# A change to a kernel

A Trainium2 kernel in Tile for eight cores. Each change is traced through the code before it is run; then its result is given, and at the end why.

## The inputs

From the reference program:

~~~python
kernel_name = 'mk_decoder_postln_d1_seqx_r2_f0848a'
~~~

The reference program's inputs, by name, type and shape, before any split over the cores:

~~~text
x: bfloat16 [16, 256, 2048]
ctx_4096: bfloat16 [16, 256, 2048]
L0_attn_bv_q: bfloat16 [4, 512]
L0_attn_bv_k: bfloat16 [4, 512]
L0_attn_bv_v: bfloat16 [4, 512]
L0_xattn_Wq: bfloat16 [512, 256]
L0_xattn_Wk: bfloat16 [512, 256]
L0_xattn_Wv: bfloat16 [512, 256]
L0_xattn_Wo: bfloat16 [256, 512]
L0_xattn_bo: bfloat16 [256]
L0_xattn_g: bfloat16 [1, 256, 1]
L0_ffn_router_w: bfloat16 [4, 2048]
L0_ffn_A: bfloat16 [4, 16, 2048]
L0_ffn_B: bfloat16 [4, 2048, 16]
~~~

## The kernel

This version passes the check below.

~~~python
import random
from concourse import mybir, bass
from concourse.masks import make_identity
from concourse.libnrt import PhysicalAddress, get_dma_mask_from_physical, logical_to_physical_core_id
BF = mybir.dt.bfloat16
F32 = mybir.dt.float32
A = mybir.AluOpType
AF = mybir.ActivationFunctionType
AX = mybir.AxisListType
ET = mybir.EngineType
NB = 2
T = 256
D = 2048
H = 4
EPS = 1e-5
BANKS = 8
def input_shard_spec():
    c8 = ("core_a", "core_b", "hbm")
    return {"x": (c8, None, None), "ctx_4096": (c8, None, None)}
def _phys(logical):
    return logical_to_physical_core_id(logical, 0, trn_type="TRN2")
class Obj:
    def __init__(self, plan, name, alloc=None, slot=None, t=None):
        self.name, self.alloc, self.t = name, alloc, t
        self.writer, self.readers, self.touch = {}, {}, set()
        self.base = set()
        self.psum = False
        if slot is not None:
            prev = plan.slots.get(slot)
            if prev is not None:
                self.prev = prev
                self.base = prev.touch
            plan.slots[slot] = self
class Plan:
    def __init__(self):
        self.ops, self.slots = [], {}
    def op(self, forms, r=(), w=(), alloc=(), after=(), lat=0.0):
        i = len(self.ops)
        deps = set(after)
        def norm(x):
            return x if isinstance(x, tuple) else (x, None)
        for x in r:
            o, p = norm(x)
            for k in (list(o.writer) if p is None else [p, None]):
                if k in o.writer:
                    deps.add(o.writer[k])
            deps |= o.base
            o.readers.setdefault(p, set()).add(i)
            o.touch.add(i)
        for x in w:
            o, p = norm(x)
            deps |= o.base
            for k in (set(o.writer) | set(o.readers) if p is None else {p, None}):
                if k in o.writer:
                    deps.add(o.writer[k])
                deps |= o.readers.get(k, set())
            if p is None:
                o.writer, o.readers = {None: i}, {}
            else:
                o.writer[p] = i
                o.readers[p] = set()
            o.touch.add(i)
        deps.discard(i)
        self.ops.append(dict(i=i, forms=forms, deps=deps, alloc=list(alloc), lat=lat, objs=[norm(x)[0] for x in list(r) + list(w)]))
        return i
    def prepare(self):
        ops = self.ops
        n = len(ops)
        self.succ = [[] for _ in range(n)]
        for o in ops:
            for d in o["deps"]:
                self.succ[d].append(o["i"])
        self.rank0 = [0.0] * n
        for i in range(n - 1, -1, -1):
            o = ops[i]
            self.rank0[i] = min(f[1] for f in o["forms"]) + o["lat"] + max((self.rank0[s] + 0.17 for s in self.succ[i]), default=0.0)
        self.gate = [set() for _ in range(n)]
        for o in ops:
            for p in o["alloc"]:
                for s in self.succ[o["i"]]:
                    if any(q is p for q in ops[s]["objs"]):
                        self.gate[o["i"]] |= {d for d in ops[s]["deps"] if d != o["i"] and not any(q is p for q in ops[d]["objs"])}
        self.uses = {}
        for o in ops:
            o["banked"] = list({id(x): x for x in o["objs"] if x.psum}.values())
            for p in o["banked"]:
                self.uses[id(p)] = self.uses.get(id(p), 0) + 1
    def forward(self, prio, delta=0.1):
        ops, succ, gate = self.ops, self.succ, self.gate
        n = len(ops)
        placed = [False] * n
        left = [len(o["deps"]) for o in ops]
        gleft = [len(g) for g in gate]
        gsucc = [[] for _ in range(n)]
        for i, g in enumerate(gate):
            for d in g:
                gsucc[d].append(i)
        uses = dict(self.uses)
        est = [None] * n
        def arm(i):
            est[i] = []
            for f in ops[i]["forms"]:
                rt = 0.0
                for d in ops[i]["deps"]:
                    t = done[d] + (0.12 if eng_of[d] == f[0] else 0.2)
                    if t > rt:
                        rt = t
                est[i].append((rt, f))
        done, start = [0.0] * n, [0.0] * n
        eng_of = [None] * n
        free = {f[0]: 0.0 for o in ops for f in o["forms"]}
        banks = [0.0] * BANKS
        held, where = {}, {}
        last = {}
        order = []
        ready = {i for i in range(n) if left[i] == 0}
        for i in ready:
            arm(i)
        while ready:
            cands = []
            m = 1e9
            two = sorted(t for t in banks if t is not None)
            for i in ready:
                na = len(ops[i]["alloc"])
                if na > len(two) or gleft[i]:
                    continue
                bt = two[na - 1] if na else 0.0
                bs, be, bf = 0.0, 1e9, None
                for rt, f in est[i]:
                    st = max(rt, bt, free[f[0]])
                    if st + f[1] < be:
                        bs, be, bf = st, st + f[1], f
                cands.append((bs, i, bf))
                if bs < m:
                    m = bs
            if not cands:
                return None
            st, i, f = max((c for c in cands if c[0] <= m + delta), key=lambda c: (prio[c[1]], -c[1]))
            o = ops[i]
            ready.discard(i)
            placed[i] = True
            free[f[0]] = st + f[1]
            start[i] = st
            done[i] = st + f[1] + o["lat"]
            eng_of[i] = f[0]
            for p in o["alloc"]:
                b = min((x for x in range(BANKS) if banks[x] is not None and banks[x] <= st), key=lambda x: -banks[x])
                banks[b] = None
                held[id(p)] = b
                where[id(p)] = (p, b)
            for p in o["banked"]:
                k = id(p)
                uses[k] -= 1
                last[k] = max(last.get(k, 0.0), done[i])
                if uses[k] == 0:
                    banks[held[k]] = last[k] + 0.2
            order.append((i, f))
            for s in gsucc[i]:
                gleft[s] -= 1
            for s in succ[i]:
                left[s] -= 1
                if left[s] == 0:
                    ready.add(s)
                    arm(s)
        if len(order) != n:
            return None
        return dict(finish=max(done), order=order, start=start, done=done, eng=eng_of, where=where)
    def backward(self, fw):
        ops, succ = self.ops, self.succ
        n = len(ops)
        cost = [0.0] * n
        for i, f in fw["order"]:
            cost[i] = f[1]
        left = [len(succ[i]) for i in range(n)]
        eng = fw["eng"]
        free = {}
        late = [0.0] * n
        ready = {i: 0.0 for i in range(n) if left[i] == 0}
        while ready:
            m = min(max(t + ops[i]["lat"], free.get(eng[i], 0.0)) for i, t in ready.items())
            i = max((i for i, t in ready.items() if max(t + ops[i]["lat"], free.get(eng[i], 0.0)) <= m + 0.1), key=lambda i: fw["done"][i])
            t = max(ready.pop(i) + ops[i]["lat"], free.get(eng[i], 0.0))
            late[i] = t + cost[i]
            free[eng[i]] = late[i]
            for d in ops[i]["deps"]:
                left[d] -= 1
                if left[d] == 0:
                    ready[d] = max(late[s] + (0.12 if eng[s] == eng[d] else 0.2) for s in succ[d])
        return late
    def schedule(self, tries=300):
        self.prepare()
        n = len(self.ops)
        rng = random.Random(7)
        best, bp, log = None, self.rank0, []
        for k in range(tries):
            if k and k % 2 == 0:
                late = self.backward(best)
                w = rng.choice((0.0, 0.3, 0.6))
                prio = [w * a + (1 - w) * b for a, b in zip(bp, late)]
            else:
                prio = list(bp)
            if k > 1:
                amp = rng.choice((0.3, 1.0, 3.0))
                q = rng.choice((0.05, 0.3, 1.0))
                prio = [a + (rng.gauss(0, amp) if rng.random() < q else 0.0) for a in prio]
            fw = self.forward(prio, rng.choice((0.05, 0.1, 0.25)))
            if fw is None:
                continue
            log.append(fw["finish"])
            if best is None or fw["finish"] <= best["finish"]:
                best, bp = fw, prio
        for p, b in best["where"].values():
            p.bank = b
        self.best, self.log = best, log
        self.finish = best["finish"]
        return best["order"]
def kernel(tc, ins, outs):
    nc = tc.nc
    V, S, G, PE, SP = nc.vector, nc.scalar, nc.gpsimd, nc.tensor, nc.sync
    x, ctx, out = ins["x"], ins["ctx_4096"], outs[0]
    rsd = [nc.dram_tensor(f"rsd{k}", [8, 1024], BF) for k in range(4)]
    rx = [nc.dram_tensor(f"rx{k}", [7, 128, D], BF) for k in range(4)]
    with (
        tc.tile_pool(name="const", bufs=1) as cp,
        tc.tile_pool(name="main", bufs=1) as up,
        tc.tile_pool(name="psum", bufs=1, space=bass.MemoryType.PSUM) as pp,
        tc.collective(replica_groups=[list(range(8))], shared_outs=[r[:] for r in rx], sems=4) as cc,
    ):
        plan = Plan()
        op = plan.op
        def sb(name, shape, dtype=BF, slot=None):
            tag = slot or name
            return Obj(plan, name, lambda: up.tile(list(shape), dtype, name=name, tag=tag, bufs=1), slot)
        def ps(name, n=512, dtype=F32):
            o = Obj(plan, name)
            o.psum = True
            o.alloc = lambda: pp.tile([128, n], dtype, name=name, tag=f"bank{o.bank}", bufs=1)
            return o
        def psb(name):
            return ps(name, 1024, BF)
        def have(t, name):
            return Obj(plan, name, t=t)
        def pe(cost, fn, **k):
            return op([("PE", cost, fn)], **k)
        def dve(cost, fn, **k):
            return op([("DVE", cost, fn)], **k)
        def act(cost, fn, **k):
            return op([("ACT", cost, fn)], **k)
        def pool(cost, fn, **k):
            return op([("POOL", cost, fn)], **k)
        def evac(ca, cd, fn, **k):
            return op([("ACT", ca, lambda: fn(S.copy)), ("DVE", cd, lambda: fn(V.tensor_copy))], **k)
        def load(cost, fn, w):
            return op([("LOAD", cost, fn)], w=w, lat=2.9)
        xs = [sb(f"x{b}", (128, 2, D), slot=f"xin{b}") for b in range(NB)]
        cs = [sb(f"ctx{b}", (128, 2, D), slot=f"cin{b}") for b in range(NB)]
        raw0 = sb("raw0", (128, 4096), slot="eqA")
        raw1 = sb("raw1", (128, 4096), slot="eqB")
        bvr = sb("bvr", (48, 128))
        sgn = sb("sgn", (128, D))
        bog = sb("bog", (128, 2, 2))
        def v4(o, lo, a):
            return o.t[:, lo:lo + 1024].rearrange("p (a c) -> p a c", a=a)
        def wk_raw(): return v4(raw0, 0, 4)
        def wq_raw(): return v4(raw0, 1024, 4)
        def wo_raw(): return v4(raw0, 2048, 2)
        def wv(): return v4(raw0, 3072, 4)
        def ld_in(o, src, i):
            return lambda: SP.dma_start(out=o.t[:, :, i * 1024:i * 1024 + 1024],
                                        in_=src.rearrange("(a p) d -> p a d", p=128)[:, :, i * 1024:i * 1024 + 1024])
        def ld_bv():
            for i, nm in enumerate(("q", "k", "v")):
                S.dma_start(out=bvr.t[16 * i:16 * i + 16, :],
                            in_=ins[f"L0_attn_bv_{nm}"].rearrange("h (a p) -> (h a) p", p=128))
        def ld_w(dst, nm):
            return lambda: SP.dma_start(out=dst(), in_=ins[nm].rearrange("(a p) c -> p a c", p=128))
        def ld_small():
            with nc.allow_non_contiguous_dma(reason="two 256-element vectors"):
                SP.dma_start(out=bog.t[:, 0, :], in_=ins["L0_xattn_bo"].rearrange("(a p) -> p a", p=128))
                SP.dma_start(out=bog.t[:, 1, :], in_=ins["L0_xattn_g"].rearrange("o (a p) u -> p (o a u)", p=128))
        def ld_a():
            SP.dma_start(out=raw1.t[0:64, 0:D], in_=ins["L0_ffn_A"].rearrange("e r f -> (e r) f"))
            SP.dma_start(out=raw1.t[64:68, 0:D], in_=ins["L0_ffn_router_w"][:, :])
        def ld_b():
            SP.dma_start(out=raw1.t[:, D:D + 1024].rearrange("p (e l r) -> p e l r", e=4, l=16),
                         in_=ins["L0_ffn_B"].rearrange("e (p l) r -> p e l r", l=16))
        op([("LDACT", 0.1, ld_bv)], w=[bvr], lat=6.6)
        first = [
            load(1.6, ld_in(xs[0], x[0], 0), [(xs[0], 0)]),
            load(1.6, ld_in(xs[0], x[0], 1), [(xs[0], 1)]),
            load(0.8, ld_w(wk_raw, "L0_xattn_Wk"), [(raw0, "wk")]),
            load(1.6, ld_in(cs[0], ctx[0], 0), [(cs[0], 0)]),
            load(1.6, ld_in(cs[0], ctx[0], 1), [(cs[0], 1)]),
            load(1.6, lambda: SP.dma_start(out=sgn.t[:], in_=ins["L0_attn_bv_v"].rearrange("h d -> (h d)").partition_broadcast(128)), [sgn]),
            load(0.8, ld_w(wq_raw, "L0_xattn_Wq"), [(raw0, "wq")]),
            load(0.8, ld_w(wv, "L0_xattn_Wv"), [(raw0, "wv")]),
            load(0.8, ld_w(wo_raw, "L0_xattn_Wo"), [(raw0, "wo")]),
            load(1.6, ld_in(xs[1], x[1], 0), [(xs[1], 0)]),
            load(1.6, ld_in(xs[1], x[1], 1), [(xs[1], 1)]),
            load(1.6, ld_in(cs[1], ctx[1], 0), [(cs[1], 0)]),
            load(1.6, ld_in(cs[1], ctx[1], 1), [(cs[1], 1)]),
            load(1.0, ld_a, [(raw1, "a")]),
            load(1.0, ld_b, [(raw1, "b")]),
            load(0.3, ld_small, [bog]),
        ]
        loads = list(plan.ops)
        ident = cp.tile([128, 128], BF, name="ident")
        ones = cp.tile([128, 128], BF, name="ones")
        mask = cp.tile([128, 384], BF, name="mask")
        blk = cp.tile([128, 2], BF, name="blk")
        mhalf = cp.tile([128, 1], F32, name="mhalf")
        tri = cp.tile([128, 4, 4], F32, name="tri")
        def constants():
            V.memset(ones[:], 1.0)
            make_identity(nc, ident[:])
            V.memset(mhalf[:], -0.5)
            V.memset(mask[:], 1.0)
            for c0 in (0, 256):
                G.affine_select(out=mask[:, c0:c0 + 128], in_=mask[:, c0:c0 + 128], compare_op=A.is_ge, fill=0.0,
                                base=0, pattern=[[1, 128]], channel_multiplier=-1)
            V.memset(blk[:], 0.0)
            V.memset(blk[0:64, 0:1], 1.0)
            V.memset(blk[64:128, 1:2], 1.0)
            V.memset(tri[:], 0.0)
            for e in range(1, 4):
                V.memset(tri[:, e, 0:e], 1.0)
        warm = ps("warm", 128)
        def warmup():
            for i in range(36):
                PE.matmul(warm.t[:], lhsT=ones[:], rhs=ones[:], start=True, stop=True)
        pe(4.0, warmup, w=[warm], alloc=[warm])
        bvT = sb("bvT", (128, 48)); babs = sb("babs", (128, 48)); bsg = sb("bsg", (128, 48), F32)
        wsg = sb("wsg", (128, 16), F32); alpha = sb("alpha", (128, 12), F32)
        ch = sb("ch", (128, 4), F32); av = sb("av", (128, 4), F32)
        tbv = psb("t_bv"); tal = ps("t_al", 48)
        pe(0.06, lambda: PE.transpose(tbv.t[:, 0:48], bvr.t[:], ident[0:48, 0:48]), r=[bvr], w=[tbv], alloc=[tbv])
        dve(0.1, lambda: V.tensor_copy(bvT.t[:], tbv.t[:, 0:48]), r=[tbv], w=[bvT])
        act(0.2, lambda: S.activation(babs.t[:], bvT.t[:], AF.Abs), r=[bvT], w=[babs])
        def f_bsg():
            V.tensor_scalar(bsg.t[:], bvT.t[:], 0.0, 2.0, A.is_ge, A.mult)
            V.tensor_scalar(bsg.t[:], bsg.t[:], -1.0, None, A.add)
            V.tensor_mul(wsg.t[:], bsg.t[:, 0:16], bsg.t[:, 16:32])
        dve(0.5, f_bsg, r=[bvT], w=[bsg, wsg])
        pe(0.06, lambda: PE.matmul(tal.t[:], lhsT=ones[:], rhs=babs.t[:], start=True, stop=True), r=[babs], w=[tal], alloc=[tal])
        def f_al():
            V.reduce_sum(alpha.t[:], tal.t[:].rearrange("p (g a) -> p g a", a=4), axis=AX.X)
            V.scalar_tensor_tensor(ch.t[:], alpha.t[:, 0:4], 2.0 * (512 ** -0.5) / (512.0 * 512.0), alpha.t[:, 4:8], A.mult, A.mult)
            V.tensor_scalar(av.t[:], alpha.t[:, 8:12], 0.5 / 512.0, None, A.mult)
        dve(0.5, f_al, r=[tal], w=[alpha, ch, av])
        def f_sgn():
            V.tensor_scalar(sgn.t[:], sgn.t[:], 0.0, 2.0, A.is_ge, A.mult)
            V.tensor_scalar(sgn.t[:], sgn.t[:], -1.0, None, A.add)
        dve(1.3, f_sgn, r=[sgn], w=[sgn])
        wkT = sb("wkT", (128, 2, 512)); wqT = sb("wqT", (128, 2, 512)); woT = sb("woT", (128, 4, 256))
        def wtr(name, dst, srcs, part):
            p = psb(name)
            def tr():
                for i, s_ in enumerate(srcs()):
                    PE.transpose(p.t[:, i * 128:i * 128 + 128], s_, ident[:])
            pe(0.54, tr, r=[(raw0, part)], w=[p], alloc=[p])
            evac(0.95, 0.62, lambda cpy: cpy(dst.t[:].rearrange("p a b -> p (a b)"), p.t[:]), r=[p], w=[dst])
        pT = sb("pT", (128, 2, 8, 256))
        def load_wk():
            wtr("t_wk", wkT, lambda: [wk_raw()[:, o, c * 128:c * 128 + 128] for c in range(2) for o in range(4)], "wk")
        def load_wq():
            wtr("t_wq", wqT, lambda: [wq_raw()[:, o, c * 128:c * 128 + 128] for c in range(2) for o in range(4)], "wq")
        def load_p():
            wtr("t_wo", woT, lambda: [wo_raw()[:, o, a * 128:a * 128 + 128] for a in range(4) for o in range(2)], "wo")
            for hp in range(4):
                q2 = [ps(f"pp{hp}{i}") for i in range(2)]
                def mm(hp=hp, q2=q2):
                    for ct in range(2):
                        for i in range(2):
                            PE.matmul(q2[i].t[:, ct * 256:ct * 256 + 256], lhsT=wv()[64 * i:64 * i + 64, hp, ct * 128:ct * 128 + 128],
                                      rhs=woT.t[64 * i:64 * i + 64, hp, :], start=True, stop=True, tile_position=(64 * i, 0))
                pe(0.4, mm, r=[(raw0, "wv"), woT], w=q2, alloc=q2)
                for i in range(2):
                    evac(0.5, 0.65, lambda cpy, hp=hp, i=i, q2=q2: cpy(pT.t[:, :, 2 * hp + i, :], q2[i].t[:].rearrange("p (c o) -> p c o", c=2)),
                         r=[q2[i]], w=[(pT, 2 * hp + i)])
        asum = sb("asum", (128, 68), F32)
        aT = sb("aT", (128, 16, 68)); bT = sb("bT", (64, D))
        def b_lm(): return raw1.t[:, D + 1024:2 * D].rearrange("p (l e r) -> p l e r", l=16, e=4)
        def load_ffn():
            for half in range(2):
                p = psb(f"t_a{half}")
                def tr(half=half, p=p):
                    for i in range(8):
                        f = half * 8 + i
                        PE.transpose(p.t[:, i * 68:(i + 1) * 68], raw1.t[0:68, f * 128:f * 128 + 128], ident[0:68, 0:68])
                pe(0.4, tr, r=[(raw1, "a")], w=[p], alloc=[p])
                evac(0.55, 0.38, lambda cpy, half=half, p=p: cpy(aT.t[:, half * 8:half * 8 + 8, :].rearrange("p a b -> p (a b)"), p.t[:, 0:544]),
                     r=[p], w=[(aT, half)])
            ap = ps("asum", 68)
            def asm():
                for f in range(16):
                    PE.matmul(ap.t[:], lhsT=ones[:], rhs=aT.t[:, f, :], start=(f == 0), stop=(f == 15))
            pe(0.7, asm, r=[aT], w=[ap], alloc=[ap])
            dve(0.15, lambda: V.tensor_copy(asum.t[:], ap.t[:]), r=[ap], w=[asum])
            pool(1.0, lambda: G.tensor_copy(b_lm().rearrange("p l e r -> p e l r"), raw1.t[:, D:D + 1024].rearrange("p (e l r) -> p e l r", e=4, l=16)),
                 r=[(raw1, "b")], w=[(raw1, "lm")])
            for half in range(2):
                p = psb(f"t_b{half}")
                def tr(half=half, p=p):
                    for i in range(8):
                        PE.transpose(p.t[0:64, i * 128:i * 128 + 128], b_lm()[:, half * 8 + i].rearrange("p e r -> p (e r)"), ident[:])
                pe(0.54, tr, r=[(raw1, "lm")], w=[p], alloc=[p])
                dve(1.15, lambda half=half, p=p: V.tensor_copy(bT.t[:].rearrange("k (p l) -> k l p", l=16)[:, half * 8:half * 8 + 8, :],
                                                               p.t[0:64, :].rearrange("k (l p) -> k l p", p=128)),
                    r=[p], w=[(bT, half)])
        bo = sb("bo", (128, 2), F32); g16 = sb("g16", (128, 2), F32)
        def f_bog():
            V.tensor_copy(bo.t[:], bog.t[:, 0, :])
            V.tensor_scalar(g16.t[:], bog.t[:, 1, :], 16.0, None, A.mult)
        dve(0.2, f_bog, r=[bog], w=[bo, g16])
        junk = sb("junk", (128, 512))
        class Norm:
            def __init__(self, name, pre, key):
                self.name, self.pre, self.key = name, pre, key
                self.sums = sb(name + "_s", (128, 4), F32)
                self.ssq = sb(name + "_q", (128, 4), F32)
            def square(self, i):
                act(0.58, lambda: S.activation(junk.t[:], self.pre()[:, i * 512:i * 512 + 512], AF.Square, accum_out=self.ssq.t[:, i:i + 1]),
                    r=[self.key(i)], w=[(self.ssq, i), (junk, self.name + str(i))])
            def stats(self, eps=None):
                self.st = sb(self.name + "_st", (128, 5), F32)
                scr = sb(self.name + "_scr", (128, 8), F32)
                st = self.st
                def a():
                    V.tensor_scalar(scr.t[:, 0:4], self.sums.t[:], -1.0 / D, 0.0, A.mult, A.add, accum_out=st.t[:, 0:1])
                    V.tensor_scalar(st.t[:, 1:2], st.t[:, 0:1], -1.0, None, A.mult)
                dve(0.3, a, r=[self.sums], w=[(scr, 0), (st, 0)])
                def b():
                    V.tensor_scalar(scr.t[:, 4:8], self.ssq.t[:], 1.0 / D, 0.0, A.mult, A.add, accum_out=st.t[:, 2:3])
                    V.scalar_tensor_tensor(st.t[:, 3:4], st.t[:, 0:1], st.t[:, 1:2], st.t[:, 2:3], A.mult, A.add)
                    V.tensor_scalar(st.t[:, 3:4], st.t[:, 3:4], 0.0, EPS if eps is None else eps.t[:], A.max, A.add)
                dve(0.55, b, r=[self.ssq, (st, 0)] + ([] if eps is None else [eps]), w=[(scr, 1), (st, 1)])
                pool(0.55, lambda: G.tensor_tensor(st.t[:, 4:5], st.t[:, 3:4], mhalf[:, 0:1], A.pow), r=[(st, 1)], w=[(st, 2)])
            def eps_below(self):
                e = sb(self.name + "_e", (128, 1), F32)
                pool(0.15, lambda: G.tensor_scalar(e.t[:], self.st.t[:, 3:4], EPS, None, A.mult), r=[(self.st, 1)], w=[e])
                return e
            def apply(self):
                st = self.st
                for i in range(2):
                    def ap(e, i=i):
                        sl = self.pre()[:, i * 1024:i * 1024 + 1024]
                        e.tensor_scalar(sl, sl, st.t[:, 0:1], st.t[:, 4:5], A.add, A.mult)
                    ks = [self.key(2 * i), self.key(2 * i + 1)]
                    op([("DVE", 0.46, lambda ap=ap: ap(V)), ("POOL", 1.25, lambda ap=ap: ap(G))], r=ks + [(st, 0), (st, 2)], w=ks)
        tanhs = []
        def attn(b):
            xb = xs[b]
            xT = sb(f"xT{b}", (128, 16, 256), slot="xT")
            xw = sb(f"xw{b}", (128, 16, 256), slot="xw")
            v = sb(f"v{b}", (128, 2, D), slot="v")
            at = sb(f"at{b}", (128, 4, 384), slot="at")
            for g in range(4):
                p = psb(f"t_x{b}{g}")
                def tr(g=g, p=p):
                    for i in range(4):
                        for tt in range(2):
                            PE.transpose(p.t[:, (i * 2 + tt) * 128:(i * 2 + tt) * 128 + 128],
                                         xb.t[:, tt, (g * 4 + i) * 128:(g * 4 + i) * 128 + 128], ident[:])
                pe(0.54, tr, r=[(xb, g // 2)], w=[p], alloc=[p])
                evac(0.95, 0.62, lambda cpy, g=g, p=p: cpy(xT.t[:, g * 4:g * 4 + 4, :].rearrange("p a b -> p (a b)"), p.t[:]), r=[p], w=[(xT, g)])
                def sg(g=g):
                    for i in range(4):
                        db = g * 4 + i
                        V.tensor_scalar(xw.t[:, db, :], xT.t[:, db, :], wsg.t[:, db:db + 1], None, A.mult)
                dve(0.8, sg, r=[(xT, g), wsg], w=[(xw, g)])
            for tt in range(2):
                for hf in range(2):
                    def vm(e, tt=tt, hf=hf):
                        sl = slice(hf * 1024, hf * 1024 + 1024)
                        e.tensor_tensor(v.t[:, tt, sl], xb.t[:, tt, sl], sgn.t[:, sl], A.mult)
                    op([("DVE", 0.6, lambda vm=vm: vm(V)), ("POOL", 2.15, lambda vm=vm: vm(G))], r=[(xb, hf), sgn], w=[(v, (tt, hf))])
            for h in range(H):
                sc = ps(f"sc{b}{h}", 384)
                def mm(h=h, sc=sc):
                    for st in range(2):
                        for k in range(4):
                            db = h * 4 + k
                            PE.matmul(sc.t[:, 256 * st:256 * st + (256 if st == 0 else 128)],
                                      lhsT=xw.t[:, db, st * 128:st * 128 + 128], rhs=xT.t[:, db, st * 128:256],
                                      start=(k == 0), stop=(k == 3))
                pe(0.82, mm, r=[(xT, h), (xw, h)], w=[sc], alloc=[sc])
                th = sb(f"th{b}{h}", (128, 384), slot=f"th{h % 2}")
                def tanh(h=h, sc=sc, th=th):
                    S.activation(th.t[:], sc.t[:], AF.Tanh, scale=ch.t[:, h:h + 1])
                tanhs.append(act(0.45, tanh, r=[sc, ch], w=[th]))
                dve(0.48, lambda h=h, th=th: V.scalar_tensor_tensor(at.t[:, h, :], th.t[:], 1.0, mask[:], A.add, A.mult), r=[th], w=[(at, h)])
            x1 = sb(f"x1_{b}", (128, 2, D))
            lns = []
            for tt in range(2):
                ln = Norm(f"ln1_{b}{tt}", lambda tt=tt: x1.t[:, tt], lambda i, tt=tt: (x1, (tt, i)))
                for h in range(H):
                    p = ps(f"av{b}{tt}{h}")
                    def mm(tt=tt, h=h, p=p):
                        for st in range(tt + 1):
                            c0 = 0 if tt == 0 else (128 if st == 0 else 256)
                            PE.matmul(p.t[:], lhsT=at.t[:, h, c0:c0 + 128], rhs=v.t[:, st, h * 512:h * 512 + 512], start=(st == 0), stop=(st == tt))
                    pe(0.27 * (tt + 1), mm, r=[(at, h)] + [(v, (st, h // 2)) for st in range(tt + 1)], w=[p], alloc=[p])
                    def ad(tt=tt, h=h, p=p, ln=ln):
                        sl = slice(h * 512, h * 512 + 512)
                        V.scalar_tensor_tensor(x1.t[:, tt, sl], p.t[:], av.t[:, h:h + 1], xb.t[:, tt, sl], A.mult, A.add,
                                               accum_out=ln.sums.t[:, h:h + 1])
                    dve(0.66, ad, r=[p, av, (xb, h // 2)], w=[(x1, (tt, h)), (ln.sums, h)])
                    ln.square(h)
                ln.stats()
                lns.append(ln)
            return x1, lns
        def ctx_path(b):
            c = cs[b]
            cT = sb(f"cT{b}", (128, 16, 256), slot="cT")
            ek = [sb(f"ek{b}{i}", (128, 8, 512), slot=f"ek{i}") for i in range(2)]
            gacc = [ps(f"gacc{b}{i}") for i in range(2)]
            for g in range(4):
                p = psb(f"t_c{b}{g}")
                def tr(g=g, p=p):
                    for i in range(4):
                        for ct in range(2):
                            PE.transpose(p.t[:, (i * 2 + ct) * 128:(i * 2 + ct) * 128 + 128],
                                         c.t[:, ct, (g * 4 + i) * 128:(g * 4 + i) * 128 + 128], ident[:])
                pe(0.54, tr, r=[(c, g // 2)], w=[p], alloc=[p])
                evac(0.95, 0.62, lambda cpy, g=g, p=p: cpy(cT.t[:, g * 4:g * 4 + 4, :].rearrange("p a b -> p (a b)"), p.t[:]), r=[p], w=[(cT, g)])
                for i in range(4):
                    nt = g * 4 + i
                    p = ps(f"k{b}{nt}")
                    def mm(nt=nt, p=p):
                        for ct in range(2):
                            PE.matmul(p.t[:], lhsT=c.t[:, ct, nt * 128:nt * 128 + 128], rhs=wkT.t[:, ct, :], start=(ct == 0), stop=(ct == 1))
                    pe(0.54, mm, r=[(c, g // 2), wkT], w=[p], alloc=[p])
                    act(0.48, lambda nt=nt, p=p: S.activation(ek[nt // 8].t[:, nt % 8, :], p.t[:], AF.Exp), r=[p], w=[(ek[nt // 8], nt)])
                    def gm(nt=nt):
                        for ct in range(2):
                            PE.matmul(gacc[ct].t[:], lhsT=cT.t[:, nt, ct * 128:ct * 128 + 128], rhs=ek[nt // 8].t[:, nt % 8, :],
                                      start=(nt == 0), stop=(nt == 15))
                    pe(0.54, gm, r=[(cT, g), (ek[nt // 8], nt)], w=gacc, alloc=gacc if nt == 0 else ())
            zp = ps(f"z{b}", 4)
            def z():
                for ot in range(4):
                    for nt in range(16):
                        PE.matmul(zp.t[:, ot:ot + 1], lhsT=ek[nt // 8].t[:, nt % 8, ot * 128:ot * 128 + 128],
                                  rhs=ones[:, 0:1], start=(nt == 0), stop=(nt == 15))
            pe(1.7, z, r=ek, w=[zp], alloc=[zp])
            rz = sb(f"rz{b}", (128, 4), F32)
            dve(0.1, lambda: V.reciprocal(rz.t[:], zp.t[:]), r=[zp], w=[rz])
            gT = sb(f"gT{b}", (128, 2, 512), slot="gT")
            for ct in range(2):
                evac(0.5, 0.63, lambda cpy, ct=ct: cpy(gT.t[:, ct, :], gacc[ct].t[:]), r=[gacc[ct]], w=[(gT, ct)])
            mT = sb(f"mT{b}", (128, 4, 256))
            for ot in range(4):
                mp = ps(f"m{b}{ot}", 256)
                def mm(ot=ot, mp=mp):
                    for i in range(2):
                        h = 2 * ot + i
                        for ct in range(2):
                            PE.matmul(mp.t[64 * i:64 * i + 64, :], lhsT=gT.t[:, ct, h * 64:h * 64 + 64], rhs=pT.t[:, ct, h, :],
                                      start=(ct == 0), stop=(ct == 1), tile_position=(0, 64 * i))
                pe(0.35, mm, r=[gT, (pT, 2 * ot), (pT, 2 * ot + 1)], w=[mp], alloc=[mp])
                dve(0.4, lambda ot=ot, mp=mp: V.tensor_scalar(mT.t[:, ot, :], mp.t[:], rz.t[:, ot:ot + 1], 0.125, A.mult, A.mult), r=[mp, rz], w=[(mT, ot)])
            return mT
        def fold(b, x1, lns):
            wq = sb(f"wq{b}", (128, 2, 512), slot="wq")
            nm = sb(f"nm{b}", (128, 2))
            gs = sb(f"gs{b}", (128, 2), F32)
            qb = sb(f"qb{b}", (128, 4), F32)
            for tt in range(2):
                st = lns[tt].st
                op([("DVE", 0.26, lambda tt=tt, st=st: V.tensor_scalar(wq.t[:, tt, :], wqT.t[:, tt, :], st.t[:, 4:5], None, A.mult)),
                    ("POOL", 0.7, lambda tt=tt, st=st: G.tensor_scalar(wq.t[:, tt, :], wqT.t[:, tt, :], st.t[:, 4:5], None, A.mult))],
                   r=[(st, 2), wqT], w=[(wq, tt)])
                pool(0.15, lambda tt=tt, st=st: G.tensor_copy(nm.t[:, tt:tt + 1], st.t[:, 0:1]), r=[(st, 0)], w=[(nm, tt)])
                def f_gs(tt=tt, st=st):
                    G.tensor_tensor(gs.t[:, tt:tt + 1], st.t[:, 3:4], st.t[:, 4:5], A.mult)
                    G.tensor_tensor(gs.t[:, tt:tt + 1], gs.t[:, tt:tt + 1], g16.t[:, tt:tt + 1], A.mult)
                pool(0.3, f_gs, r=[(st, 1), (st, 2), g16], w=[(gs, tt)])
            qp = ps(f"qb{b}", 4)
            def mm():
                for ot in range(4):
                    for ct in range(2):
                        PE.matmul(qp.t[:, ot:ot + 1], lhsT=wq.t[:, ct, ot * 128:ot * 128 + 128], rhs=nm.t[:, ct:ct + 1], start=(ct == 0), stop=(ct == 1))
            pe(0.25, mm, r=[wq, nm], w=[qp], alloc=[qp])
            dve(0.1, lambda: V.tensor_copy(qb.t[:], qp.t[:]), r=[qp], w=[qb])
            return x1, wq, qb, gs, [ln.eps_below() for ln in lns]
        def q_path(b, att):
            x1, wq, qb = att[:3]
            sl = ("eqA", "eqB") if b == 0 else ("xT", "xw")
            eq = [sb(f"eq{b}{i}", (128, 2, D), slot=sl[i]) for i in range(2)]
            stp = ps(f"st{b}", 128)
            def stv(): return stp.t[:].rearrange("p (m h n) -> p m h n", m=2, h=8)
            for np_ in range(2):
                for i in range(2):
                    c = np_ * 2 + i
                    for ot in range(4):
                        p = ps(f"q{b}{c}{ot}")
                        def mm(c=c, ot=ot, p=p):
                            for ct in range(2):
                                PE.matmul(p.t[:], lhsT=wq.t[:, ct, ot * 128:ot * 128 + 128], rhs=x1.t[:, ct, c * 512:c * 512 + 512],
                                          start=(ct == 0), stop=(ct == 1))
                        pe(0.54, mm, r=[wq, (x1, (0, c)), (x1, (1, c))], w=[p], alloc=[p])
                        act(0.48, lambda c=c, ot=ot, p=p: S.activation(eq[ot // 2].t[:, ot % 2, c * 512:c * 512 + 512], p.t[:], AF.Exp, bias=qb.t[:, ot:ot + 1]),
                            r=[p, qb], w=[(eq[ot // 2], (ot, 2 * c)), (eq[ot // 2], (ot, 2 * c + 1))])
                    def st(np_=np_, i=i):
                        for n2 in range(4):
                            nt = i * 4 + n2
                            n0 = np_ * 1024 + nt * 128
                            for ot in range(4):
                                PE.matmul(stv()[:, np_, 2 * ot:2 * ot + 2, nt], lhsT=eq[ot // 2].t[:, ot % 2, n0:n0 + 128], rhs=blk[:], start=True, stop=True)
                    pe(0.48, st, r=[(eq[ot // 2], (ot, 2 * c + u)) for ot in range(4) for u in range(2)], w=[(stp, c)],
                       alloc=[stp] if c == 0 else ())
                tr_ = psb(f"t_rs{b}{np_}")
                rs = sb(f"rs{b}{np_}", (128, 64))
                def rc(np_=np_, rs=rs):
                    with nc.allow_low_precision(reason="softmax reciprocals as a bf16 factor"):
                        V.reciprocal(rs.t[:], stp.t[:, np_ * 64:np_ * 64 + 64])
                dve(0.48, rc, r=[(stp, 2 * np_), (stp, 2 * np_ + 1)], w=[rs])
                pe(0.1, lambda rs=rs, p=tr_: PE.transpose(p.t[0:64, 0:128], rs.t[:], ident[:]), r=[rs], w=[tr_], alloc=[tr_])
                rT = sb(f"rT{b}{np_}", (64, 128))
                dve(0.14, lambda rT=rT, p=tr_: V.tensor_copy(rT.t[:], p.t[0:64, 0:128]), r=[tr_], w=[rT])
                rb = sb(f"rb{b}{np_}", (128, 4, 1024), slot="rb")
                d = rsd[2 * b + np_]
                def wr(d=d, rT=rT):
                    SP.dma_start(out=d[:, :].rearrange("h (n p) -> (h n) p", p=128), in_=rT.t[:])
                def rd(d=d, rb=rb):
                    for h2 in range(2):
                        SP.dma_start(out=rb.t[64 * h2:64 * h2 + 64],
                                     in_=d[:, :].rearrange("(o t) n -> t o n", t=2)[h2].partition_broadcast(64))
                dd = have(d, f"rsd{np_}")
                op([("LOAD", 0.1, wr)], r=[rT], w=[dd], lat=2.2)
                op([("LOAD", 3.2, rd)], r=[dd], w=[rb], lat=2.2)
                for otp in range(2):
                    def ml(np_=np_, otp=otp, rb=rb):
                        e = eq[otp].t[:, :, np_ * 1024:np_ * 1024 + 1024]
                        V.tensor_mul(e, e, rb.t[:, 2 * otp:2 * otp + 2, :])
                    ks = [(eq[otp], (otp * 2 + o2, np_ * 4 + j)) for o2 in range(2) for j in range(4)]
                    dve(1.15, ml, r=[rb] + ks, w=ks)
            return eq
        def xout(b, att, qn, mT):
            x1, gs, e1 = att[0], att[3], att[4]
            t = sb(f"t{b}", (128, 2, D), slot=f"xin{b}")
            sq = sb(f"sq{b}", (128, 2, D), slot=f"cin{b}")
            ln = [Norm(f"ln2_{b}{o}", lambda o=o: t.t[:, o], lambda i, o=o: (t, (o, i))) for o in range(2)]
            for c in range(4):
                sl = slice(c * 512, c * 512 + 512)
                for o in range(2):
                    p = ps(f"o{b}{c}{o}")
                    def mm(o=o, p=p, sl=sl):
                        for ot in range(4):
                            PE.matmul(p.t[:], lhsT=mT.t[:, ot, o * 128:o * 128 + 128], rhs=qn[ot // 2].t[:, ot % 2, sl],
                                      start=(ot == 0), stop=(ot == 3))
                    pe(1.07, mm, r=[mT] + [(qn[ot // 2], (ot, 2 * c + u)) for ot in range(4) for u in range(2)], w=[p], alloc=[p])
                    op([("ACT", 0.57, lambda o=o, p=p, sl=sl: S.activation(t.t[:, o, sl], p.t[:], AF.Identity, bias=bo.t[:, o:o + 1])),
                        ("DVE", 0.66, lambda o=o, p=p, sl=sl: V.tensor_scalar(t.t[:, o, sl], p.t[:], bo.t[:, o:o + 1], None, A.add))],
                       r=[p, bo], w=[(t, (o, c))])
                def f_sq(e, sl=sl):
                    e.tensor_tensor(sq.t[:, :, sl], t.t[:, :, sl], t.t[:, :, sl], A.mult)
                ks = [(t, (o, c)) for o in range(2)]
                op([("DVE", 0.6, lambda f=f_sq: f(V)), ("POOL", 2.2, lambda f=f_sq: f(G))], r=ks, w=[(sq, c)])
                ss = ps(f"ss{b}{c}")
                def mm(sl=sl, ss=ss):
                    for ct in range(2):
                        PE.matmul(ss.t[:], lhsT=ones[:], rhs=sq.t[:, ct, sl], start=(ct == 0), stop=(ct == 1))
                pe(0.54, mm, r=[(sq, c)], w=[ss], alloc=[ss])
                lg = sb(f"lnss{b}{c}", (128, 512), F32, slot=f"lnss{c % 2}")
                rbc = sb(f"rbc{b}{c}", (128, 512), slot=f"rbc{c % 2}")
                def f_ln(lg=lg, ss=ss):
                    S.activation(lg.t[:], ss.t[:], AF.Ln)
                act(0.5, f_ln, r=[ss], w=[lg], after=[table])
                act(0.5, lambda lg=lg, rbc=rbc: S.activation(rbc.t[:], lg.t[:], AF.Exp, scale=-0.5), r=[lg], w=[rbc])
                def tm(sl=sl, rbc=rbc):
                    V.tensor_scalar(rbc.t[:], rbc.t[:], 1e12, None, A.min)
                    V.tensor_mul(t.t[:, :, sl], t.t[:, :, sl], rbc.t[:].unsqueeze(1).to_broadcast([128, 2, 512]))
                dve(0.95, tm, r=[rbc] + ks, w=[rbc] + ks)
                for o in range(2):
                    def ad(o=o, c=c, sl=sl):
                        V.scalar_tensor_tensor(t.t[:, o, sl], t.t[:, o, sl], gs.t[:, o:o + 1], x1.t[:, o, sl], A.mult, A.add,
                                               accum_out=ln[o].sums.t[:, c:c + 1])
                    dve(0.66, ad, r=[(t, (o, c)), (gs, o), (x1, (o, c))], w=[(t, (o, c)), (ln[o].sums, c)])
                    ln[o].square(c)
            for o in range(2):
                ln[o].stats(e1[o])
            return t, ln
        sends, stored = [], []
        def ffn(b, x2ln, tt):
            x2, l2 = x2ln[0], x2ln[1][tt]
            k = b * 2 + tt
            x2T = sb(f"x2T{k}", (128, 16, 128), slot=f"x2T{k % 2}")
            for g in range(2):
                p = psb(f"t_x2{k}{g}")
                def tr(g=g, p=p):
                    for i in range(8):
                        f = g * 8 + i
                        PE.transpose(p.t[:, i * 128:i * 128 + 128], x2.t[:, tt, f * 128:f * 128 + 128], ident[:])
                pe(0.54, tr, r=[(x2, (tt, 2 * g)), (x2, (tt, 2 * g + 1))], w=[p], alloc=[p])
                evac(0.95, 0.62, lambda cpy, g=g, p=p: cpy(x2T.t[:, g * 8:g * 8 + 8, :].rearrange("p a b -> p (a b)"), p.t[:]), r=[p], w=[(x2T, g)])
            mp = ps(f"mid{k}", 68)
            def mm():
                for f in range(16):
                    PE.matmul(mp.t[:], lhsT=x2T.t[:, f, :], rhs=aT.t[:, f, :], start=(f == 0), stop=(f == 15))
            pe(0.7, mm, r=[x2T, aT], w=[mp], alloc=[mp])
            nmx = sb(f"nmx{k}", (128, 1), F32); ex = sb(f"ex{k}", (128, 4), F32);
            gt = sb(f"gt{k}", (128, 4, 4), F32); eqt = sb(f"eqt{k}", (128, 4, 4), F32); rank = sb(f"rank{k}", (128, 4), F32)
            se = sb(f"se{k}", (128, 1), F32); gm = sb(f"gm{k}", (128, 4, 16)); rse = sb(f"rse{k}", (128, 2), F32); gmT = sb(f"gmT{k}", (64, 128))
            md = sb(f"md{k}", (128, 68), F32)
            st2 = l2.st
            dve(0.16, lambda: V.scalar_tensor_tensor(md.t[:], asum.t[:], st2.t[:, 0:1], mp.t[:], A.mult, A.add), r=[asum, (st2, 0), mp], w=[md])
            def f_nmx():
                V.tensor_reduce(nmx.t[:], md.t[:, 64:68], axis=AX.X, op=A.max, negate=True)
                V.tensor_mul(nmx.t[:], nmx.t[:], st2.t[:, 4:5])
            dve(0.25, f_nmx, r=[md, (st2, 2)], w=[nmx])
            act(0.2, lambda: S.activation(ex.t[:], md.t[:, 64:68], AF.Exp, bias=nmx.t[:], scale=st2.t[:, 4:5]), r=[md, nmx, (st2, 2)], w=[ex])
            def rk():
                lj = md.t[:, 64:68].unsqueeze(1).to_broadcast([128, 4, 4])
                le = md.t[:, 64:68].unsqueeze(2).to_broadcast([128, 4, 4])
                V.tensor_tensor(gt.t[:], lj, le, A.is_gt)
                V.tensor_tensor(eqt.t[:], lj, le, A.is_equal)
                V.tensor_mul(eqt.t[:], eqt.t[:], tri[:])
                V.tensor_add(gt.t[:], gt.t[:], eqt.t[:])
                V.reduce_sum(rank.t[:], gt.t[:], axis=AX.X)
            dve(0.95, rk, r=[md], w=[gt, eqt, rank])
            def gmf():
                V.scalar_tensor_tensor(ex.t[:], rank.t[:], 2.0, ex.t[:], A.is_lt, A.mult, accum_out=se.t[:])
                V.tensor_tensor(gm.t[:], md.t[:, 0:64].rearrange("p (e r) -> p e r", r=16), ex.t[:].unsqueeze(2).to_broadcast([128, 4, 16]), A.mult)
            dve(0.4, gmf, r=[rank, ex, md], w=[ex, se, gm])
            tg = psb(f"t_gm{k}")
            pe(0.1, lambda: PE.transpose(tg.t[0:64, 0:128], gm.t[:].rearrange("p e r -> p (e r)"), ident[:]), r=[gm], w=[tg], alloc=[tg])
            dve(0.14, lambda: V.tensor_copy(gmT.t[:], tg.t[0:64, 0:128]), r=[tg], w=[gmT])
            def rs():
                V.tensor_scalar(rse.t[:, 0:1], se.t[:], 0.25, None, A.mult)
                V.reciprocal(rse.t[:, 1:2], rse.t[:, 0:1])
            dve(0.25, rs, r=[se], w=[rse])
            y = sb(f"y{k}", (128, D), slot=f"y{k % 3}")
            ln = Norm(f"ln3_{k}", lambda: y.t[:], lambda i: (y, i))
            for i in range(4):
                p = ps(f"d{k}{i}")
                sl = slice(i * 512, i * 512 + 512)
                pe(0.31, lambda p=p, sl=sl: PE.matmul(p.t[:], lhsT=gmT.t[:], rhs=bT.t[:, sl], start=True, stop=True), r=[gmT, bT], w=[p], alloc=[p])
                dve(0.66, lambda p=p, sl=sl, i=i: V.scalar_tensor_tensor(y.t[:, sl], p.t[:], rse.t[:, 1:2], x2.t[:, tt, sl], A.mult, A.add,
                                                                         accum_out=ln.sums.t[:, i:i + 1]),
                    r=[p, rse, (x2, (tt, i))], w=[(y, i), (ln.sums, i)])
                ln.square(i)
            ln.stats(l2.eps_below())
            ln.apply()
            sent = Obj(plan, f"sent{k}")
            op([("OUT", 5.4, lambda: send(b, tt, y.t))], r=[y], w=[sent], lat=5.2)
            op([("OUT", 12.7, lambda: store(b, tt, y.t))], r=[y, sent], after=list(stored), lat=2.5)
            stored[:] = [len(plan.ops) - 1]
        def send(b, tt, y):
            k = b * 2 + tt
            first_send = not sends
            sends.append(k)
            for arm in tc.SwitchCoreId([ET.Pool], n=128):
                r = arm.logical % 8
                chip = arm.logical - r
                p0 = _phys(chip)
                if r == 0:
                    if first_send:
                        cc.wait_entry_barrier(synchronizes=[q[:] for q in rx])
                else:
                    pa = PhysicalAddress.from_phys(p0)
                    cc.remote_dma(rx[k][r - 1], y[:], remote_sem=cc.sems[k], pid=pa.pnc, routing_id=pa.rid,
                                  dma_engine_mask=get_dma_mask_from_physical(arm.pa.phys, p0))
        def store(b, tt, y):
            k = b * 2 + tt
            for arm in tc.SwitchCoreId([ET.Pool], n=128):
                if arm.logical % 8 == 0:
                    p0 = _phys(arm.logical)
                    n = sum(bin(get_dma_mask_from_physical(_phys(arm.logical + j), p0)).count("1") for j in range(1, 8))
                    cc.wait_inc(cc.sems[k], n, acquire=[rx[k][:]])
            for arm in tc.SwitchCoreId([ET.SP], n=128):
                if arm.logical % 8 == 0:
                    SP.dma_start(out=out.rearrange("(r b) t n -> r b t n", b=2)[1:8, b, tt * 128:tt * 128 + 128, :], in_=rx[k][:])
                    SP.dma_start(out=out[b, tt * 128:tt * 128 + 128, :], in_=y[:])
        x1a = attn(0)
        load_wk()
        load_wq()
        load_p()
        x1b = attn(1)
        table = act(1.3, lambda: S.preload_act_table_set("natural_log_exp_and_others"), after=list(tanhs))
        load_ffn()
        m = [ctx_path(0), None]
        x1a = fold(0, *x1a)
        q0 = q_path(0, x1a)
        x2a = xout(0, x1a, q0, m[0])
        for tt in range(2):
            ffn(0, x2a, tt)
        m[1] = ctx_path(1)
        x1b = fold(1, *x1b)
        q1 = q_path(1, x1b)
        x2b = xout(1, x1b, q1, m[1])
        for tt in range(2):
            ffn(1, x2b, tt)
        order = plan.schedule()
        print("PLAN", plan.finish)
        constants()
        n_ld = len(loads)
        with tc.manual_schedule(engines={ET.PE, ET.Activation, ET.DVE, ET.Pool}):
            for i, f in order:
                o = plan.ops[i]
                for ob in o["objs"]:
                    if ob.t is None and ob.alloc is not None:
                        ob.t = ob.alloc()
                f[2]()
~~~

## The check

Each version is built for the chip and then run in the instruction-level simulator with its race detector on. The run must end, and the outputs must be finite and agree with the reference within bounds. A version can fail by a data race, a semaphore race, a deadlock, NaN or inf, wrong values, a read of memory that it has not written, or a refusal by the build. The simulator fills memory that was never written with NaN and refuses most reads of bytes that still belong to an earlier tile. Tile gives a tile its slot at its first write; tiles of one tag take their slots in the order in which the code first writes them, while other ready work may be reordered; a deadlock over slots is found when the kernel is built.

## Change 1, to the kernel above

~~~diff
--- before.py
+++ after.py
@@ -24,7 +24,7 @@
         self.name, self.alloc, self.t = name, alloc, t
         self.writer, self.readers, self.touch = {}, {}, set()
         self.base = set()
-        self.psum = False
+        self.psum, self.opened = False, None
         if slot is not None:
             prev = plan.slots.get(slot)
             if prev is not None:
@@ -60,6 +60,11 @@
                 o.writer[p] = i
                 o.readers[p] = set()
             o.touch.add(i)
+        for x in list(r) + list(w):
+            if norm(x)[0].opened is not None:
+                deps.add(norm(x)[0].opened)
+        for p in alloc:
+            p.opened = i
         deps.discard(i)
         self.ops.append(dict(i=i, forms=forms, deps=deps, alloc=list(alloc), lat=lat, objs=[norm(x)[0] for x in list(r) + list(w)]))
         return i
@@ -448,6 +453,8 @@
                     ks = [self.key(2 * i), self.key(2 * i + 1)]
                     op([("DVE", 0.46, lambda ap=ap: ap(V)), ("POOL", 1.25, lambda ap=ap: ap(G))], r=ks + [(st, 0), (st, 2)], w=ks)
         tanhs = []
+        stores = []
+        sends, stored, own, reads = [], [], [], []
         def attn(b):
             xb = xs[b]
             xT = sb(f"xT{b}", (128, 16, 256), slot="xT")
@@ -628,7 +635,7 @@
                                      in_=d[:, :].rearrange("(o t) n -> t o n", t=2)[h2].partition_broadcast(64))
                 dd = have(d, f"rsd{np_}")
                 op([("LOAD", 0.1, wr)], r=[rT], w=[dd], lat=2.2)
-                op([("LOAD", 3.2, rd)], r=[dd], w=[rb], lat=2.2)
+                reads[:] = [op([("LOAD", 3.2, rd)], r=[dd], w=[rb], lat=2.2)]
                 for otp in range(2):
                     def ml(np_=np_, otp=otp, rb=rb):
                         e = eq[otp].t[:, :, np_ * 1024:np_ * 1024 + 1024]
@@ -681,7 +688,6 @@
             for o in range(2):
                 ln[o].stats(e1[o])
             return t, ln
-        sends, stored = [], []
         def ffn(b, x2ln, tt):
             x2, l2 = x2ln[0], x2ln[1][tt]
             k = b * 2 + tt
@@ -746,6 +752,7 @@
             op([("OUT", 5.4, lambda: send(b, tt, y.t))], r=[y], w=[sent], lat=5.2)
             op([("OUT", 12.7, lambda: store(b, tt, y.t))], r=[y, sent], after=list(stored), lat=2.5)
             stored[:] = [len(plan.ops) - 1]
+            stores.append(len(plan.ops) - 1)
         def send(b, tt, y):
             k = b * 2 + tt
             first_send = not sends
@@ -771,7 +778,10 @@
             for arm in tc.SwitchCoreId([ET.SP], n=128):
                 if arm.logical % 8 == 0:
                     SP.dma_start(out=out.rearrange("(r b) t n -> r b t n", b=2)[1:8, b, tt * 128:tt * 128 + 128, :], in_=rx[k][:])
-                    SP.dma_start(out=out[b, tt * 128:tt * 128 + 128, :], in_=y[:])
+                    own.append((b, tt, y))
+                    while k != 2 and own:
+                        b_, t_, y_ = own.pop(0)
+                        SP.dma_start(out=out[b_, t_ * 128:t_ * 128 + 128, :], in_=y_[:])
         x1a = attn(0)
         load_wk()
         load_wq()
@@ -791,6 +801,7 @@
         x2b = xout(1, x1b, q1, m[1])
         for tt in range(2):
             ffn(1, x2b, tt)
+        plan.ops[stores[0]]["deps"].add(reads[0])
         order = plan.schedule()
         print("PLAN", plan.finish)
         constants()
~~~

### Trace

1. The hunks in order.
   - `Obj` gains `opened`.
   - `Plan.op` adds a dependency on the op that allocated a PSUM object, for every later op that reads or writes it.
   - Lists `stores`, `own` and `reads` appear, and `sends`/`stored` move up.
   - `q_path` records its `rd` op in `reads`.
   - `ffn` appends each store's index to `stores`.
   - `store` queues `(b, tt, y)` in `own` and emits nothing from it when `k == 2`.
   - Before scheduling, `plan.ops[stores[0]]["deps"].add(reads[0])`.
   - No shape, pool tag or semaphore constant changes.

2. `opened`. `p.opened = i` runs after the test loop, so an allocating op does not depend on itself, and `deps.discard(i)` follows anyway. For a single-op bank such as `sc`, `av` or `d`, the reader already depended on the writer. Only two kinds of object have several writers: `gacc` (16 `gm` ops) and `stp` (`st` for c = 0..3). For `stp`, c = 1 previously had no edge to c = 0, since the keys `(stp, c)` differ. Now it does, so no op touches the bank before it is allocated.

3. Can the new edges make the gate unsatisfiable? `prepare` builds `gate[alloc op]` from the deps of its successors that use the same `p`. For `gacc`, `gm` nt = 1..15 are now direct successors of nt = 0. The gate of nt = 0 therefore contains the `Exp` ops for nt = 1..15, the `cT` evacuations and, through the `gT` evacuations, the earlier users of slot `gT`. Each `Exp` depends on its `k` matmul and on `ek.base`. For b = 0 the base is empty; for b = 1 it holds `gm`, `z` and the exps of b = 0. None of them depends on `gm` nt = 0 of the same b. The `k` matmuls take one bank each, returned after the `Exp`, so eight banks suffice without `gacc` held.

4. The same for `stp`: the gate of c = 0 now holds the exps of c = 1..3. They need `wq`, `x1`, `qb` and the `eq` slots, not the reciprocal `rc`. Deps of `rc` that touch `stp` are filtered out. The graph stays acyclic, `forward` can place everything, and `best` is not None.

5. `reads[0]`. `reads[:] = [...]` overwrites, so after `q_path(1)` it holds the `rd` of b = 1, np = 1. `stores[0]` is the store of k = 0, with a lower index. In `prepare`, `rank0` runs from high index to low, so `rank0[reads[0]]` sees 0.0 for that successor. That alters a priority only. `left` and `succ` are built from the same `deps`, so placement is correct.

6. Does that edge close a cycle? Successors of store 0 are store 1 (`after=list(stored)`) and, through `base`, the writers and readers of the y of k = 3, since `y{k % 3}` gives slots y0, y1, y2, y0. Those ops lie in `ffn(1, ..., 1)`, after `xout(1)`. The last `rd` depends on `wr`, `rT`, `rs`, `stp`, the exps and slot `rb`, whose earlier users are multiplies. None of these touches a y, a `sent` or a store. No cycle.

7. Blocking at run time. On core 0, store k puts `cc.wait_inc(cc.sems[k], n, ...)` on Pool. The other seven cores' `remote_dma` needs their own y and no signal from core 0's store. A later store 0 leaves each wait satisfiable; each k keeps its own semaphore and its own `n`. Sends of a later k may now precede store 0 on Pool; they land in another `rx[k]`. The entry barrier still goes with the first traced send.

8. `own`. The body under `for arm in tc.SwitchCoreId([ET.SP], n=128)` is Python executed per arm; `send` computes `first_send` and `sends.append(k)` outside its loop for that reason. `own.append` is inside. With n = 128, arms 0, 8, ..., 120 pass the test: 16 arms.
   - k = 0: arm 0 appends, then pops its own entry and emits one DMA. Arm 8 does likewise, and arm 120 too. `own` ends empty. k = 1 is the same.
   - k = 2: `while k != 2` is false, so 16 identical entries `(1, 0, y2)` remain.
   - k = 3, arm 0: append gives 17; 16 pops emit y2 to `out[1, 0:128]`, then y3 goes to `out[1, 128:256]`. Arm 8: one append, one pop, only y3.

9. So arms 8..120 lose the y2 store, while arm 0 has it sixteen times. Which arm runs? Eight cores are named, with `r = arm.logical % 8` and `replica_groups=[list(range(8))]`, so logical 0..7 is the natural reading, and core 0 takes arm 0. Arms visited in descending order would leave core 0 without the rows; the iterator is not printed. On the ascending reading core 0 writes every row.

10. Are sixteen writes to the same DRAM bytes a race? The Trainium skill on DMA says two DMAs through one engine are not ordered and only the completion semaphore orders them. SP here is not in raw order without waits, however: Tile tracks WAW and emits the waits. The code rests on DRAM tracking already, as `wr` to `rsd` followed by `rd` carries no explicit wait. The same data goes each time, so the cost is serialised time. Differing DMA counts per arm already existed, 2 against 0.

11. Lifetime of y2 at its late read: slot `y2` is taken only by k = 2, so nothing reuses the bytes before store 3. The y of k = 0 is read in store 0, and its successor in slot `y0` depends on that through `base`. Is y2 final by then? `ln.apply()` precedes send and store 2, and store 3 follows store 2 through `stored`, which also places the append before the pop. No PSUM or SBUF operand form is new.

12. Weighing. The scheduler edits are acyclic, and the delayed waits can be met. The riskiest access is the deferred `out[b_, t_ * 128:...]` store from y2, emitted sixteen times in arm 0 and missing in arms 8..120. It is closed for this run by core 0 taking arm 0, by `tag` y2 having one tenant, and by Tile's WAW waits. What remains is the unprinted arm order (missing rows) and the duplicate writes being flagged as a race. Forecast: the version is expected to pass, with that reservation.

Verdict before the run: it passes the check (chance of passing: 64 in 100).

### Result

The version passed the check.

## Why change 1 passed

A near version deadlocked:

~~~text
concourse.bass_interp.DeadlockException: Deadlock detected!
Tile q013_700 (needed by I-701, InstMatmult from kernel.py::601) is waiting for a slot of tag 'bank0' of pool 'psum' (bufs=1); all of that tag's slots are held by st0_682.
If the tiles on a line above must be live at the same time, raise bufs= for their tag or give some of them another tag.
Core 0, ins I-702, InstMatmult from kernel.py::601 deadlocked waiting for instruction I-701, InstMatmult from kernel.py::601 to start in instruction I-702
Core 0, ins I-704, InstMatmult from kernel.py::601 deadlocked waiting for instruction I-702, InstMatmult from kernel.py::601 to start in instruction I-704
[cut]
~~~

From that version to this one:

~~~diff
--- before.py
+++ after.py
@@ -25,5 +25,5 @@
         self.writer, self.readers, self.touch = {}, {}, set()
         self.base = set()
-        self.psum = False
+        self.psum, self.opened = False, None
         if slot is not None:
             prev = plan.slots.get(slot)
@@ -61,4 +61,9 @@
                 o.readers[p] = set()
             o.touch.add(i)
+        for x in list(r) + list(w):
+            if norm(x)[0].opened is not None:
+                deps.add(norm(x)[0].opened)
+        for p in alloc:
+            p.opened = i
         deps.discard(i)
         self.ops.append(dict(i=i, forms=forms, deps=deps, alloc=list(alloc), lat=lat, objs=[norm(x)[0] for x in list(r) + list(w)]))
~~~

The place that broke is `stp`, the bank of the softmax sums. `q_path` writes it from four `st` ops under the keys `(stp, c)`, and only c = 0 carries `alloc=[stp]`. Without `opened`, c = 2 has no edge to c = 0. `forward` may then place c = 2 or c = 3 while its bank model still counts the bank as free, because it sets `banks[b] = None` only when the `alloc` op is placed.

At emission, however, the first op touching an object runs `ob.t = ob.alloc()`, under the tag `bank{o.bank}`. The near version's message fits this: `q013_700` wants `bank0`, while `st0_682` already has it. q013 is b = 0, c = 1, ot = 3, and the c = 1 `st` needs its exponential. So `st0` cannot be released before q013 runs. The c = 1 `st` therefore cannot come before q013, and had c = 0 come first, `forward` would have kept `bank0` from q013 until every user of `stp` was placed. By elimination the early writer was c = 2 or c = 3; the message does not name it.

`p.opened = i` with `deps.add(norm(x)[0].opened)` makes every other user follow the opener. It also makes c = 1 to 3 successors, so `gate` holds c = 0 until the exponentials for c = 1 to 3 are placed as well. The deciding rule comes from the code: a bank may be touched only after the planner has assigned it. The near version's message shows what follows when it is broken.

The trace in hindsight. The forecast was right. Step 2 decided it: "no op touches the bank before it is allocated"; steps 3 and 4 show that the widened gates can still be met.

Step 7 is false: "store k puts `cc.wait_inc(cc.sems[k], n, ...)` on Pool" as blocking. That call executes nothing and holds no engine. Core 0's later reads and writes of `rx[k]`, here SP's read, wait for the count.

Step 9 rested on the unprinted arm order. The pass settles that core 0's rows arrive, and in the simulator that the sixteen repeated y2 writes of step 10 raise no race report. It settles nothing about a chip, not run here.

To carry over. In a planner that books a bank at one op but creates the tile at first emission, check that every other op touching that bank depends on the booking op, above all where several ops write it under separate keys.
